# A change to a kernel

A Trainium2 kernel in raw Bass. Each change is traced through the code before it is run; then its result is given, and at the end why.

## The inputs

From the reference program:

~~~python
kernel_name = 'mk_adj_resnorm_d4_adj_r2_b1f5b5'
~~~

The reference program's inputs, by name, type and shape:

~~~text
x: float32 [128, 128, 128]
adj: float32 [128, 128, 128]
nodemask: float32 [128, 128]
L0_gnn_W: float32 [128, 128]
L0_gnn_bias: float32 [128]
L0_gnn_prelu_a: float32 []
L1_gnn_weight: float32 [128, 128]
L1_gnn_bias: float32 [128]
L2_gnn_weight: float32 [5, 128, 128]
L2_gnn_w_ih: float32 [384, 128]
L2_gnn_w_hh: float32 [384, 128]
L2_gnn_b_ih: float32 [384]
L2_gnn_b_hh: float32 [384]
L3_gnn_W1: float32 [5, 128, 256]
L3_gnn_b1: float32 [5, 256]
L3_gnn_W2: float32 [5, 256, 128]
L3_gnn_b2: float32 [5, 128]
L3_gnn_fusion_w: float32 [5]
~~~

## The kernel

This version passes the check below. Parts that the changes do not touch are left out, as marked.

~~~python
from contextlib import ExitStack
import concourse.bass as bass
from concourse import mybir
ALU = mybir.AluOpType
ACT = mybir.ActivationFunctionType
F32 = mybir.dt.float32
BF16 = mybir.dt.bfloat16
F16 = mybir.dt.float16
AX_X = mybir.AxisListType.X
P = 128
EPS = 1e-5
RUNS = [[(0, 25)], [(0, 9)], [(0, 1), (9, 6)], [(6, 3), (12, 3)], [(3, 3), (9, 3)]]
# ... lines 13 to 19 left out
def graph_stack_kernel(nc, x, adj, nodemask, w0, bias0, prelu_a, w1, bias1, gw, w_ih, w_hh,
                       b_ih, b_hh, l3_w1, l3_b1, l3_w2, l3_b2, fusion_w, out):
    B, N, D = x.shape
    L = gw.shape[0]
    G4 = 4
    STEPS_A = B // G4
# ... lines 26 to 31 left out
    ALONE, PIECES = 8, 5
# ... lines 33 to 35 left out
    GC = 16
# ... lines 37 to 52 left out
    with ctx:
        def sem(name):
            return ctx.enter_context(nc.semaphore(name))
        def sb(name, shape, dt=F32, scope=ctx):
            return scope.enter_context(nc.sbuf_tensor(name, shape, dt))
        x2 = sb("x2", [P, B * D])
# ... lines 59 to 61 left out
        alpha = sb("alpha", [P, 1])
# ... lines 63 to 73 left out
        minus = sb("minus", [P, GC])
# ... lines 75 to 83 left out
        psum = ctx.enter_context(nc.psum_tensor("psum", [P, 8 * 512], F32))
        bank = [psum[:, i * 512:(i + 1) * 512] for i in range(8)]
# ... lines 86 to 90 left out
        def part(shape, dt=F32):
# ... lines 92 to 125 left out
        X3 = [sb(f"x3q{i}", [P, QUADS * D]) for i in range(2)]
# ... lines 127 to 133 left out
        prep = pieces(shared, prep0)
        sc_raw = prep((2 * 3 + L) * P)
        wT = prep((3 + L) * P)
        mask_sb = prep(P)
        bias_in = [prep(D) for i in range(2)]
        bias_rest = [prep(D // 2).bitcast(BF16) for i in range(2)]
        prep = pieces(X3[0])
        ones_row = prep(P, rows=1)
        small = prep(P, rows=SMALL)
        w_max, w_min, w_abs = prep(2 * 3 + L), prep(2 * 3 + L), prep(2 * 3 + L)
# ... lines 144 to 150 stand in the diff
        cmp_a = v2[:, 0:sum(SQ)]
# ... lines 152 to 158 stand in the diff
        X1 = [tile(G4 * D) for i in range(4)]
        YT1 = tile(G4 * N)
        WS1 = [tile(G4 * D) for i in range(2)]
        bias_kn = [tile(G4 * D // 2).bitcast(BF16)[0:BIAS_K, :] for i in range(2)]
# ... lines 163 to 165 left out
        MV0, MV1 = [tile(G4 * 2) for i in range(2)], [tile(G4 * 2) for i in range(2)]
        NM1 = [tile(G4) for i in range(2)]
        VE0, VE1 = tile(G4), tile(G4)
        RS0, RS1 = [tile(G4) for i in range(2)], [tile(G4) for i in range(2)]
        assert QUADS * D == G4 * D and N == D
        YB = [sb(f"yb{s}", [P, G4 * D]) for s in range(STREAMS)]
# ... lines 172 to 184 left out
        w_bias = sem("w_bias")
# ... lines 186 to 201 left out
        l3_ld = sem("l3_ld")
        a_ld = [sem(f"a_ld{i}") for i in range(4)]
        a_tadj = sem("a_tadj")
# ... lines 205 to 211 stand in the diff
        a_nmn, a_nm1 = sem("a_nmn"), sem("a_nm1")
        a_x1, a_x2 = sem("a_x1"), sem("a_x2")
        b_lda = [sem(f"b_lda{p}") for p in range(2)]
        b_tr = [sem(f"b_tr{p}") for p in range(2)]
        b_a16, b_sxh, b_sxl, b_h0 = sem("b_a16"), sem("b_sxh"), sem("b_sxl"), sem("b_h0")
# ... lines 217 to 261 left out
        def gth(x):
            l, s, it = x
            return it * STREAMS + (s + 1)
# ... lines 265 to 276 left out
        def halves(t):
            w = G4 * D
            return t[:, 0:w], t[:, w:2 * w]
        def of_group(t, x):
# ... lines 281 to 287 stand in the diff
                first = TURN + 4 + k * REST
                for j in range(first, min(first + REST, TURN + LAST_LAG)):
                    slot(lambda lag: item(j - lag, ROUNDS - 1), (ROUNDS - 1) * TURN + j)
            for k in range(STEPS_C + 2):
# ... lines 292 to 294 left out
                else:
                    step(k, has, rest)
# ... lines 297 to 304 left out
        def by_group(lo, g):
            second = 0 < g < NG - 1
            c = GC * (OFFS[g] - NODES) if second else GC * NODES if g else 0
            return bank[lo + second][:, c:c + GC * SIZES[g]]
# ... lines 309 to 312 left out
        def cols(t, i):
            return t[:, i * P:(i + 1) * P]
# ... lines 315 to 317 left out
        def _(sp):
            def load_a(k):
                if k >= 4:
                    sp.wait_ge(a_xu, k - 3)
                m = k % 4
                sp.dma_start(v4(ADJ[m][:, :]), adj_nm[:, k * G4:(k + 1) * G4, :]).then_inc(a_ld[m], 16)
                sp.dma_start(v4(X0[m][:, :]), x_nm[:, k * G4:(k + 1) * G4, :]).then_inc(a_ld[m], 16)
            load_a(0)
            for i, b in enumerate((bias0, bias1)):
                sp.dma_start(bias_in[i][0:BIAS_K, :], b.partition_broadcast(BIAS_K)).then_inc(w_ld_bias, 16)
            sp.dma_start(alpha[:, :], prelu_a.partition_broadcast(P)).then_inc(w_ld_bias, 16)
# ... lines 329 to 335 left out
            load_a(1)
# ... lines 337 to 341 left out
            load_a(2)
            sp.dma_start(w1_sb[:, :], w1).then_inc(w_ld_w1, 16)
            sp.dma_start(fw[:, :], fusion_w.partition_broadcast(P)).then_inc(w_ld_fw, 16)
            load_a(3)
# ... lines 346 to 355 stand in the diff
                load_a(k)
            n2v = n2[:, :].rearrange("p (q c) -> p q c", c=2 * SLOTS)
# ... lines 358 to 372 left out
            def load_blocks(t):
                if t == AN_AT:
                    sp.wait_ge(l3_v, L3_AN)
# ... lines 376 to 392 left out
            def load_v(i):
                g = i // 2
                if i == 0:
                    sp.wait_ge(l3_v, L3_AN)
# ... lines 397 to 408 left out
            def store_rest(it):
                x = (L - 1, STREAMS - 1, it)
                sp.wait_ge(b_x3, gth(x))
                sp.wait_ge(b_x3h, gth(x))
                g0, g1 = it * STREAMS * G4, (it + 1) * STREAMS * G4
                for lo, hi in ((ROWS_LO, N), (NODES, ROWS_LO)):
                    sp.dma_start(out_nm[lo:hi, g0:g1, :],
                                 x2[lo:hi, g0 * D:g1 * D].rearrange("p (g d) -> p g d", d=D)).then_inc(b_out, 16)
            def slot_b(at, t):
                x = at(-1)
                if x and x[0] == 0 and x[1] < 2:
                    sp.wait_ge(b_a16, gth(x))
                    load_b(x[1] + 2, x[2])
                x = at(0)
                if x:
                    l, s, it = x
                    p = s % 2
                    if l == 2 and s < 2 and not (isinstance(it, int) and it == ROUNDS - 1):
                        sp.wait_ge(b_a16, gth(x) + 2)
                        load_b(s, it + 1)
                    if l == 0 and nth(x) > 2:
                        sp.wait_ge(b_sxl, gth(x))
# ... lines 431 to 447 left out
                if x and x[0] == L - 1:
                    l, s, it = x
                    p = s % 2
                    sp.wait_ge(b_fl, gth(x))
# ... lines 452 to 479 left out
        def _(pool):
# ... lines 481 to 486 left out
            nc.gpsimd.memset(minus[:, :], -1.0).then_inc(w_consts, 1)
# ... lines 488 to 494 left out
            def rstd(mv, ve, rs, n, s_mv, at, s_ve, s_rs):
                pool.wait_ge(s_mv, at)
                nc.gpsimd.tensor_tensor(ve[:, :], mv.rearrange("p (s t) -> p s t", t=2)[:, :, 1],
# ... lines 498 to 539 stand in the diff
                    if i == 0:
                        pool.wait_ge(l3_v, L3_DEG)
                    c0, c1 = i * 4, min(i * 4 + 4, SLOTS)
                    nc.gpsimd.tensor_tensor(dinv[:, c0:c1], deg[:, c0:c1], half[:, 0:c1 - c0], ALU.pow)\
                      .then_inc(l3_pow, 1)
            def zeros(t):
                w = B * SLOTS // ZERO_PARTS
                if 0 <= t - ZERO_M2 < ZERO_POOL:
                    part = t - ZERO_M2
                    if part == 0:
                        pool.wait_ge(a_x1, STEPS_A)
                    nc.gpsimd.memset(m2[:, part * w:(part + 1) * w], 0.0).then_inc(m2_zero, 1)
                if 0 <= t - ZERO_N2 < ZERO_POOL:
                    part = t - ZERO_N2
                    if part == 0:
                        pool.wait_ge(a_x2, STEPS_A)
                    nc.gpsimd.memset(n2[:, part * w:(part + 1) * w], 0.0).then_inc(n2_zero, 1)
            def slot_b(at, t):
                x = at(0)
                if x and x[0] > 0:
                    l, s, it = x
                    pool.wait_ge(b_hth, late(x))
                    nc.gpsimd.tensor_tensor(HT_LO[s % 2], HT[s][:, :], HT_HI[s % 2], ALU.subtract).then_inc(b_htl, 1)
                x = at(16)
                if x and x[0] == L - 1:
                    l, s, it = x
                    wait_apart(pool, b_ym, gth(x))
                    nc.gpsimd.tensor_tensor(YB[s][:, :], YB[s][:, :], of_group(x2, x), ALU.add).then_inc(b_y, 1)
                x = at(4)
                if x and x[0] == L - 1:
                    l, s, it = x
                    hi, lo = halves(FTP[s % 2])
                    pool.wait_ge(b_fh, gth(x))
                    nc.gpsimd.tensor_tensor(lo, HT[s][:, :], hi, ALU.subtract).then_inc(b_fl, 1)
                x = at(13)
                if x and x[0] == L - 1:
                    l, s, it = x
                    wait_apart(pool, b_ye, gth(x))
                    nc.gpsimd.tensor_tensor(v4(YB[s][:, :]), v4(YB[s][:, :]),
                                            maskT[:, bass.ds(it * (STREAMS * G4) + s * G4, G4)].unsqueeze(2)
                                            .to_broadcast([P, G4, D]), ALU.mult).then_inc(b_ym, 1)
                x = at(1)
                if x and x[0] == 0:
# ... lines 583 to 585 left out
                    nc.gpsimd.tensor_tensor(HT[s][:, :], HT_HI[s % 2], HT_LO[s % 2], ALU.add).then_inc(b_h0, 1)
                x = at(7)
                if x and x[0] == L - 1:
# ... lines 589 to 593 left out
                    nc.gpsimd.tensor_tensor(YB[s][:, :], hi, lo, ALU.add).then_inc(b_ye, 1)
# ... lines 595 to 600 left out
                if x:
# ... lines 602 to 605 left out
                    if l == 0:
                        pool.wait_ge(b_h0, gth(x))
                    nc.gpsimd.tensor_tensor(ZH[s % 2][:, :], ZW[s % 2][:, :], HT[s][:, :], ALU.mult).then_inc(b_zh, 1)
                x = at(19)
                if x and x[0] == L - 1:
                    l, s, it = x
                    pool.wait_ge(w_twice, 4)
                    pool.wait_ge(b_mv, gth(x))
                    nc.gpsimd.tensor_scalar(VEB[s][:, :], MVB[s][:, 1:2 * G4:2], twice_s[:, 0:1], twice_b[:, 0:1],
                                            ALU.mult, ALU.add).then_inc(b_ve, 1)
                    pool.wait_ge(b_ve, gth(x))
                    nc.gpsimd.tensor_tensor(RSB[s][:, :], VEB[s][:, :], half[:, 0:G4], ALU.pow).then_inc(b_rs, 1)
                    pool.wait_ge(b_rs, gth(x))
                    nc.gpsimd.tensor_tensor(NMB[s][:, :], MVB[s][:, 0:2 * G4:2], RSB[s][:, :], ALU.mult)\
                      .then_inc(b_nmn, 1)
                    pool.wait_ge(b_nmn, gth(x))
                    nc.gpsimd.tensor_tensor(NMB[s][:, :], NMB[s][:, :], minus[:, 0:G4], ALU.mult).then_inc(b_nm, 1)
            run_b(slot_b)
            def step_c(k, has, rest):
                if has(2):
                    pool.wait_ge(c_mvq, k - 1)
                    nc.gpsimd.tensor_tensor(VEQ[0:QN, :], MVQ[0:QN, 1:2 * QUADS:2], eps[0:QN, 0:QUADS], ALU.add)\
# ... lines 628 to 630 left out
                      .then_inc(c_rsq, 1)
                rest(k)
            run_c(step_c, slot_b)
# ... lines 634 to 656 stand in the diff
                if has(5):
                    wait_apart(act, a_nm1, k - 4)
                    p = (m - 5) % 2
                    for i in range(G4):
                        last = nc.scalar.activation(x2[:, bass.ds(((k - 5) * G4 + i) * D, D)],
                                                    cols(WS1[p], i), ACT.Identity,
                                                    bias=NM1[p][:, i:i + 1], scale=RS1[p][:, i:i + 1])
                    last.then_inc(a_x2, 1)
            def first_x():
                act.wait_ge(a_x2, 2)
                for s in range(2):
                    nc.scalar.activation(halves(X_OF[s])[0], of_group(x2, (0, s, 0)), ACT.Copy, scale=UP_H)\
                      .then_inc(b_sxh, 1)
            def message_weights(some):
                for l in some:
                    act.wait_ge(w_prod, l + 1)
                    nc.scalar.activation(wx_hi[:, l * GATE:(l + 1) * GATE], bank[5 + l % 3][:, 0:GATE], ACT.Copy)\
                      .then_inc(w_hi, 1)
            def weights(k):
                if k == 1:
                    act.wait_ge(w_tr, 1)
                    nc.scalar.activation(maskT[:, :], bank[5][:, 0:P], ACT.Copy, scale=1.0 / UP_H).then_inc(w_ev, 1)
                    nc.scalar.activation(smallT[:, :], bank[5][:, 2 * P:2 * P + SMALL], ACT.Copy).then_inc(w_ev, 1)
# ... lines 680 to 682 left out
                if k == 3:
                    act.wait_ge(w_tr, 2)
                    nc.scalar.activation(wT[:, 0:3 * P], bank[6][:, 0:3 * P], ACT.Copy).then_inc(w_ev, 1)
                    nc.scalar.activation(wT[:, 7 * P:8 * P], bank[6][:, 3 * P:4 * P], ACT.Copy).then_inc(w_ev, 1)
                    nc.scalar.activation(wT[:, 3 * P:7 * P], bank[5][:, :], ACT.Copy).then_inc(w_ev, 1)
                    nc.scalar.activation(wh_hi[:, :], bank[7][:, 0:3 * P], ACT.Copy).then_inc(w_hi, 1)
# ... lines 689 to 696 left out
            def apply_x2(g, some):
                p = g % 2
                wait_apart(act, a_nm1, g + 1)
                for i in some:
                    last = nc.scalar.activation(x2[:, (g * G4 + i) * D:(g * G4 + i + 1) * D], cols(WS1[p], i),
                                                ACT.Identity, bias=NM1[p][:, i:i + 1], scale=RS1[p][:, i:i + 1])
                if G4 - 1 in some:
                    last.then_inc(a_x2, 1)
            apply_x2(ALONE - 5, range(G4))
            def piece_a(part, k, m, has):
# ... lines 707 to 718 stand in the diff
                    nc.scalar.activation(ADJT[m][:, :], a_bank(3, k)[:, :], ACT.Copy).then_inc(a_adjT, 1)
                if part == 4 and has(0):
                    act.wait_ge(a_y0, k + 1)
                    nc.scalar.activation(YT0[:, :], a_bank(4, k)[:, :], ACT.Copy).then_inc(a_yT0, 1)
# ... lines 723 to 737 left out
            def slot_b(at, t):
                x = at(2)
                if x:
# ... lines 741 to 744 left out
                    nc.scalar.activation(PT_HI[s % 2][:, :], P_B, ACT.Copy, scale=UP_P / UP_H).then_inc(b_ph, 1)
# ... lines 746 to 754 left out
                if x and x[0] > 0:
# ... lines 756 to 760 left out
                    if l == 1 and s < 2:
                        act.wait_ge(b_h0, gth(x) + 2)
                    nc.scalar.activation(HT_HI[s % 2], HT[s][:, :], ACT.Copy).then_inc(b_hth, 1)
                x = at(4)
                if x and x[0] == L - 1:
                    l, s, it = x
                    if gth(x) == GROUPS - 1:
# ... lines 768 to 776 left out
                if x:
# ... lines 778 to 780 left out
                    nc.scalar.activation(RT[s % 2][:, :], R_B, ACT.Sigmoid,
                                         bias=brz[:, 0:1], scale=unscale[:, 0:1]).then_inc(b_r, 1)
                if a and a[0] in (2, 3) and a[3](4):
                    apply_x2(a[1] - 4, (0, 1) if a[0] == 2 else (2, 3))
                x = at(-12)
                if x and x[0] == 0 and x[1] < 2 and x[2] > 0:
                    l, s, it = x
                    reach(act, b_at, nth(x) - TURN)
                    reach(act, b_ye, gth(x) - 6)
                    nc.scalar.activation(halves(X_OF[s])[0], of_group(x2, x), ACT.Copy, scale=UP_H).then_inc(b_sxh, 1)
                x = at(-1)
                if x and x[0] == 0 and x[1] >= 2:
                    l, s, it = x
                    reach(act, b_at, nth(x) - STREAMS)
                    nc.scalar.activation(halves(X_OF[s])[0], of_group(x2, x), ACT.Copy, scale=UP_H).then_inc(b_sxh, 1)
                x = at(21)
                if x and x[0] == L - 1:
                    l, s, it = x
                    wait_apart(act, b_nm, gth(x))
                    for i in range(G4 // 2):
                        last = nc.scalar.activation(
                            x2[:, bass.ds(it * (STREAMS * G4 * D) + (s * G4 + i) * D, D)], cols(YB[s], i),
                            ACT.Identity, bias=NMB[s][:, i:i + 1], scale=RSB[s][:, i:i + 1])
                    last.then_inc(b_x3h, 1)
                x = at(2)
                if x:
# ... lines 807 to 809 left out
                    nc.scalar.activation(ZW[s % 2][:, :], Z_B, ACT.Sigmoid,
                                         bias=brz[:, 1:2], scale=unscale[:, 1:2]).then_inc(b_z, 1)
# ... lines 812 to 814 left out
            def step_c(k, has, rest):
# ... lines 816 to 832 left out
                if has(1):
# ... lines 834 to 836 left out
                    for g in range(NG):
                        c = OFFS[g] - NODES
                        nc.scalar.activation(oa[:, :, :, c:c + SIZES[g]] if g else ov, slots2(2, g), ACT.Relu,
                                             bias=nwb2[:, g:g + 1], scale=nw[:, g:g + 1]).then_inc(c_ro, 1)
# ... lines 841 to 847 left out
        def _(dve):
# ... lines 849 to 857 left out
            def apply(dst, tile, mv, rs, n, s_rs, at, s_out):
                dve.wait_ge(s_rs, at)
                for i in range(n):
                    last = nc.vector.tensor_scalar(dst(i), tile[:, i * D:(i + 1) * D], mv[:, 2 * i:2 * i + 1],
                                                   rs[:, i:i + 1], ALU.subtract, ALU.mult)
                last.then_inc(s_out, 1)
# ... lines 864 to 899 left out
            def bias_parts(i):
                r0, r1, r2 = 0, BIAS_ROWS, 2 * BIAS_ROWS
                b, rest, kn = bias_in[i], bias_rest[i], bias_kn[i]
                def four(t, lo, hi):
                    return t[lo:hi, 0:D].unsqueeze(1).to_broadcast([hi - lo, G4, D])
                nc.vector.tensor_copy(v4(kn[r0:r1, :]), four(b, r0, r1)).then_inc(w_bias, 1)
                nc.vector.tensor_copy(rest[0:BIAS_K, :], b[0:BIAS_K, :]).then_inc(w_bias, 1)
                dve.wait_ge(w_bias, 7 * i + 2)
                nc.vector.tensor_tensor(b[0:BIAS_K, :], b[0:BIAS_K, :], rest[0:BIAS_K, :], ALU.subtract)\
                  .then_inc(w_bias, 1)
                dve.wait_ge(w_bias, 7 * i + 3)
                nc.vector.tensor_copy(v4(kn[r1:r2, :]), four(b, r1, r2)).then_inc(w_bias, 1)
                nc.vector.tensor_copy(rest[r2:BIAS_K, :], b[r2:BIAS_K, :]).then_inc(w_bias, 1)
                dve.wait_ge(w_bias, 7 * i + 5)
                nc.vector.tensor_tensor(v4(kn[r2:BIAS_K, :]), four(b, r2, BIAS_K), four(rest, r2, BIAS_K),
# ... lines 915 to 921 stand in the diff
                ins.then_inc(w_v, 1)
                dve.wait_ge(w_v, count[0])
# ... lines 924 to 928 left out
            def gate_biases():
                dve.wait_ge(w_ev, 2)
                link(nc.vector.tensor_tensor(brz[:, :], bih[:, 0:2], bhh[:, 0:2], ALU.add))
# ... lines 932 to 938 left out
            def message_weights(some):
                for l in some:
                    dve.wait_ge(w_hi, l + 2)
                    sl = slice(l * GATE, (l + 1) * GATE)
                    nc.vector.tensor_tensor(wx_lo[:, sl], bank[5 + l % 3][:, 0:GATE], wx_hi[:, sl],
                                            ALU.subtract).then_inc(w_lo, 1)
# ... lines 945 to 953 left out
            def normalised(i):
# ... lines 955 to 977 left out
                if i == 3:
# ... lines 979 to 981 left out
                    nc.vector.tensor_tensor(deg[:, :], deg[:, :], deg0[:, :], ALU.add).then_inc(l3_v, 1)
                    dve.wait_ge(l3_v, L3_DEG)
                    nc.vector.tensor_scalar(deg0[:, :], deg0[:, :], -1.0, 1.0, ALU.mult, ALU.add).then_inc(l3_v, 1)
                if i == L3_AGAIN:
                    dve.wait_ge(l3_v, 7)
                    dve.wait_ge(l3_pow, L3_POWS)
# ... lines 988 to 997 left out
                if i == L3_AGAIN + 4:
                    dve.wait_ge(l3_v, 11)
                    for g in range(NG):
                        d = dinv[:, OFFS[g]:OFFS[g] + SIZES[g]]
# ... lines 1002 to 1024 stand in the diff
                    p = (m - 3) % 2
                    norm(WS1[p], ST1, MV1[p], G4, a_w1, k - 2, a_bs1, a_mv1)
            def first_x():
                for s in range(2):
                    hi, lo = halves(X_OF[s])
                    dve.wait_ge(b_sxh, s + 1)
                    nc.vector.scalar_tensor_tensor(lo, of_group(x2, (0, s, 0)), UP_H, hi, ALU.mult, ALU.subtract)\
                      .then_inc(b_sxl, 1)
            def first_adjacency():
                for s in range(2):
                    dve.wait_ge(b_lda[s], 16)
                    nc.vector.tensor_scalar(A16[s][:, :], ADJR[s][:, :], 0.0, None, ALU.not_equal).then_inc(b_a16, 1)
            def weights(k):
# ... lines 1038 to 1046 left out
                if k == 4:
                    dve.wait_ge(w_hi, 1)
                    nc.vector.tensor_tensor(wh_lo[:, :], bank[7][:, 0:3 * P], wh_hi[:, :],
                                            ALU.subtract).then_inc(w_lo, 1)
                    message_weights((0, 1))
                if k == 5:
# ... lines 1053 to 1061 stand in the diff
                    p = m % 2
                    norm(WS1[p], ST1, MV1[p], G4, a_w1, k - 3, a_bs1, a_mv1)
# ... lines 1064 to 1089 stand in the diff
                    l, s, it = x
                    wait_apart(dve, b_y, gth(x))
                    for i in range(G4):
                        last = nc.vector.bn_stats(STB[s][:, 6 * i:6 * i + 6], cols(YB[s], i))
                    last.then_inc(b_bs, 1)
                x = at(22)
                if x and x[0] == L - 1:
                    l, s, it = x
                    wait_apart(dve, b_rs, gth(x))
                    for i in range(G4 // 2, G4):
                        last = nc.vector.tensor_scalar(
                            x2[:, bass.ds(it * (STREAMS * G4 * D) + (s * G4 + i) * D, D)], cols(YB[s], i),
                            MVB[s][:, 2 * i:2 * i + 1], RSB[s][:, i:i + 1], ALU.subtract, ALU.mult)
# ... lines 1103 to 1111 left out
                if x:
                    l, s, it = x
                    dve.wait_ge(b_z, nth(x))
                    dve.wait_ge(b_n, nth(x))
                    nc.vector.scalar_tensor_tensor(C_B, ZW[s % 2][:, :], 1.0, C_B, ALU.subtract, ALU.mult)\
                      .then_inc(b_q, 1)
# ... lines 1118 to 1124 stand in the diff
                    l, s, it = x
                    dve.wait_ge(b_r, nth(x))
                    dve.wait_ge(b_hn, nth(x))
                    nc.vector.scalar_tensor_tensor(RT[s % 2][:, :], N_B, bhn[:, 0:1], RT[s % 2][:, :],
                                                   ALU.add, ALU.mult).then_inc(b_t1, 1)
                x = at(4)
                if x:
# ... lines 1132 to 1134 left out
                    nc.vector.scalar_tensor_tensor(HT[s][:, :], C_B, UP_H, ZH[s % 2][:, :],
                                                   ALU.mult, ALU.add).then_inc(b_h, 1)
                x = at(3)
                if x:
# ... lines 1139 to 1141 left out
                    nc.vector.tensor_tensor(RT[s % 2][:, :], I_B, RT[s % 2][:, :], ALU.add).then_inc(b_t2, 1)
                x = at(18)
                if x and x[0] == L - 1:
                    l, s, it = x
                    wait_apart(dve, b_bs, gth(x))
# ... lines 1147 to 1150 left out
                if x:
                    l, s, it = x
                    dve.wait_ge(b_ph, nth(x))
                    nc.vector.scalar_tensor_tensor(PT_LO[s % 2][:, :], P_B, UP_P / UP_H, PT_HI[s % 2][:, :],
                                                   ALU.mult, ALU.subtract).then_inc(b_pl, 1)
                for lag, some in ((-10, (0, 1)), (0, (2, 3))):
                    x = at(lag)
                    if x and x[0] == 0 and x[1] in some and (x[1] >= 2 or x[2] > 0):
                        l, s, it = x
                        hi, lo = halves(X_OF[s])
                        dve.wait_ge(b_sxh, gth(x))
# ... lines 1162 to 1172 left out
            def step_c(k, has, rest):
                if has(2):
# ... lines 1175 to 1177 left out
                    for done, (n0, cnt, at) in enumerate(ADDS):
                        if done == ADDS_FREE:
                            dve.wait_ge(c_add, (k - 2) * len(ADDS) + done)
                        nc.vector.tensor_tensor(ov[:, :, n0:n0 + cnt], ov[:, :, n0:n0 + cnt],
                                                oa[:, :, at:at + cnt], ALU.add).then_inc(c_add, 1)
# ... lines 1183 to 1220 left out
        def _(pe):
# ... lines 1222 to 1230 left out
            def weights(k):
                if k == 0:
                    pe.wait_ge(w_bias, 6)
                    pe.wait_ge(w_ld_w0, 16)
                if k == 1:
# ... lines 1236 to 1240 left out
                    nc.tensor.transpose(bank[6][0:1, 0:P], w_top[:, :], ident[:, :]).then_inc(w_topp, 1)
                if k == 2:
                    pe.wait_ge(w_bias, 13)
                    pe.wait_ge(w_ld_w1, 16)
                    pe.wait_ge(w_sc, W_TOP + 1)
                    mm(bank[6][:, 0:1], ones_row[:, :], top_all[:, :], start=True, stop=True).then_inc(w_topp, 1)
                if k == 3:
                    pe.wait_ge(w_sc, W_SCALED)
                    pe.wait_ge(w_ev, 2)
                    for g in range(3):
                        nc.tensor.transpose(bank[6][:, g * P:(g + 1) * P], cols(sc_raw, g), ident[:, :])
                        nc.tensor.transpose(bank[7][:, g * P:(g + 1) * P], cols(sc_raw, 3 + g), ident[:, :])
                    for l in range(L):
                        dst = bank[5][:, l * P:(l + 1) * P] if l < 4 else bank[6][:, 3 * P:4 * P]
                        last = nc.tensor.transpose(dst, cols(sc_raw, 6 + l), ident[:, :])
# ... lines 1256 to 1263 left out
            def four(dst, lhs, rhs, signal, bias=None):
                if bias is not None:
                    mm(dst[:, :], ones_k, bias, start=True, stop=False)
                for i in range(G4):
                    last = mm(cols(dst, i), lhs(i), rhs(i), start=bias is None, stop=bias is None or i == G4 - 1)
                last.then_inc(signal, 1)
            def step_a(k, m, has):
# ... lines 1271 to 1277 stand in the diff
                    if has(1):
                        pe.wait_ge(a_adjT, k)
                    for i in range(G4):
                        last = nc.tensor.transpose(cols(bank[0], i), cols(ADJ[m], i), ident[:, :])
                    last.then_inc(a_tadj, 1)
                if has(3):
                    mp = (m - 3) % 4
                    pe.wait_ge(a_x1, k - 2)
                    four(bank[3], lambda i: cols(X1[mp], i), lambda i: cols(ADJT[mp], i), a_y1)
                if has(0):
                    pe.wait_ge(a_adjT, k + 1)
                    four(bank[1], lambda i: cols(X0[m], i), lambda i: cols(ADJT[m], i), a_y0)
                if has(3):
                    pe.wait_ge(a_yT1, k - 2)
                    if has(4):
                        pe.wait_ge(a_w1, k - 3)
                    four(bank[4], lambda i: cols(YT1, i), lambda i: w1_sb[:, :], a_z1, bias_kn[1])
            pe.wait_ge(w_ident, 2)
            pe.wait_ge(w_consts, 5)
            run_a(pe, step_a, weights)
            def piece_a(part, k, m, has):
                dst = a_bank(part, k)
# ... lines 1300 to 1328 stand in the diff
                pe.wait_ge(c_ldx[k % 4], 16 * G4 * (k // 4 + 1))
                w4 = G4 * SLOTS
                for q in range(QUADS):
                    c = q % 2 * w4
                    last = mm(bank[2 + q // 2][:, c:c + w4], X3Q[k % 4][0:QN, q * D:(q + 1) * D],
# ... lines 1334 to 1340 left out
            def slot_b(at, t):
                x = at(2)
                if x:
                    l, s, it = x
# ... lines 1345 to 1351 stand in the diff
                        pe.wait_ge(b_hth, late(x))
                    reach(pe, b_r, n - 1)
                    hi_passes(R_B, wh_hi, wh_lo, 0, HT_HI[p], True)
# ... lines 1355 to 1357 left out
                    if l == 0:
                        pe.wait_ge(b_a16, gth(x))
                        pe.wait_ge(b_sxl, gth(x))
# ... lines 1361 to 1363 left out
                    for h, half in enumerate(halves(X_OF[s] if l == 0 else HNP[p])):
                        for i in range(G4):
                            last = mm(cols(P_B, i), cols(half, i), cols(A16[s], i), start=h == 0 and i == 0,
# ... lines 1367 to 1396 left out
            def step_c(k, has):
# ... lines 1398 to 1425 left out
                if has(1):
                    pe.wait_ge(c_tn, k)
                    for i in range(PAIRS):
                        c = i % (PAIRS // 2) * W2
                        last = mm(bank[2 + i // (PAIRS // 2)][:, c:c + W2], TN[0:W2, i * P:(i + 1) * P],
# ... lines 1431 to 1451 left out
ADDS = [(0, 9, 0), (9, 6, 10), (0, 1, 9), (6, 3, 16), (12, 3, 19), (3, 3, 22), (9, 3, 25)]
ADDS_FREE = 2
# ... lines 1454 to 1460 stand in the diff
ZERO_PARTS, ZERO_POOL = 8, 4
ZERO_M2, ZERO_N2 = 128, 140
# ... lines 1463 to 1487 left out
~~~

## The check

Each version is built for the chip and then run in the instruction-level simulator with its race detector on. The run must end, and the outputs must be finite and agree with the reference within bounds. A version can fail by a data race, a semaphore race, a deadlock, NaN or inf, wrong values, a read of memory that it has not written, or a refusal by the build. The simulator fills memory that was never written with NaN and refuses most reads of bytes that still belong to an earlier tile.

## Change 1, to the kernel above

~~~diff
--- before.py
+++ after.py
@@ -144,7 +144,7 @@
         w_top, top_all, top_bc = prep(1), prep(1, rows=1), prep(1)
         bound, scale_x, scale_h = prep(3), prep(3), prep(3)
         fw, fmx, fsum = prep(NG), prep(1), prep(1)
-        nalpha = prep(1)
+        rest = prep(1)
         prep = pieces(v1)
         adj25 = prep(NODES * NODES)
         deg, deg0, dinv = prep(SLOTS), prep(SLOTS), prep(SLOTS)
@@ -152,7 +152,7 @@
         tile = pieces(m2)
         ADJ = [tile(G4 * N) for i in range(4)]
         X0 = [tile(G4 * D) for i in range(4)]
-        YT0, UP, UN = tile(G4 * N), tile(G4 * D), tile(G4 * D)
+        YT0 = tile(G4 * N)
         WS0 = [tile(G4 * D) for i in range(2)]
         tile = pieces(n2)
         ADJT = [tile(G4 * N) for i in range(4)]
@@ -205,7 +205,7 @@
         a_adjT = sem("a_adjT")
         a_y0, a_yT0, a_z0 = sem("a_y0"), sem("a_yT0"), sem("a_z0")
         a_y1, a_yT1, a_z1 = sem("a_y1"), sem("a_yT1"), sem("a_z1")
-        a_up, a_un, a_xu, a_w0 = sem("a_up"), sem("a_un"), sem("a_xu"), sem("a_w0")
+        a_up, a_xu, a_w0 = sem("a_up"), sem("a_xu"), sem("a_w0")
         a_w1 = sem("a_w1")
         a_bs0, a_mv0, a_ve0, a_rs0 = sem("a_bs0"), sem("a_mv0"), sem("a_ve0"), sem("a_rs0")
         a_bs1, a_mv1, a_ve1, a_rs1 = sem("a_bs1"), sem("a_mv1"), sem("a_ve1"), sem("a_rs1")
@@ -281,7 +281,7 @@
             l, s, it = x
             return t[:, bass.ds(it * (STREAMS * G4 * D) + s * G4 * D, G4 * D)]
         def a_bank(part, k):
-            return bank[4 + ((k - ALONE) * PIECES + part) % 2]
+            return bank[5] if part == 1 else bank[7] if part == 0 and k == ALONE else bank[4]
         N_B, I_B, P_B, R_B, Z_B, C_B = bank[0], bank[1], bank[2], bank[3], bank[6], bank[7]
         def run_c(step, slot=None):
             def rest(k):
@@ -346,10 +346,12 @@
             def load_b(s, it):
                 q = it * STREAMS + s
                 sp.dma_start(v4(ADJR[s % 2][:, :]), adj_nm[:, bass.ds(q * G4, G4), :]).then_inc(b_lda[s % 2], 16)
-            for k in range(4, ALONE):
+            for k in range(4, ALONE - 2):
                 load_a(k)
             for s in range(2):
                 load_b(s, 0)
+            for k in range(ALONE - 2, ALONE):
+                load_a(k)
             sp.dma_start(adj25[:, :].rearrange("s (i j) -> s i j", i=NODES),
                          adj[:, 0:NODES, 0:NODES]).then_inc(w_ld_a25, 16)
             for k in range(ALONE, ALONE + 2):
@@ -498,42 +500,39 @@
                                         eps[:, 0:n], ALU.add).then_inc(s_ve, 1)
                 pool.wait_ge(s_ve, at)
                 nc.gpsimd.tensor_tensor(rs, ve[:, :], half[:, 0:n], ALU.pow).then_inc(s_rs, 1)
+            def second_scale(k, p):
+                rstd(MV1[p][:, :], VE1, RS1[p][:, :], G4, a_mv1, k - 3, a_ve1, a_rs1)
+                nc.gpsimd.tensor_tensor(NM1[p][:, :], MV1[p][:, 0:2 * G4:2], minus[:, 0:G4], ALU.mult)\
+                  .then_inc(a_nmn, 1)
+                pool.wait_ge(a_rs1, k - 3)
+                pool.wait_ge(a_nmn, k - 3)
+                nc.gpsimd.tensor_tensor(NM1[p][:, :], NM1[p][:, :], RS1[p][:, :], ALU.mult)\
+                  .then_inc(a_nm1, 1)
+            def first_scale(k, p):
+                rstd(MV0[p][:, :], VE0, RS0[p][:, :], G4, a_mv0, k - 1, a_ve0, a_rs0)
+            def apply_x1(k, m, p):
+                pool.wait_ge(a_rs0, k - 1)
+                for i in range(G4):
+                    last = nc.gpsimd.tensor_scalar(cols(X1[(m - 2) % 4], i), cols(WS0[p], i),
+                                                   MV0[p][:, 2 * i:2 * i + 1], RS0[p][:, i:i + 1],
+                                                   ALU.subtract, ALU.mult)
+                last.then_inc(a_x1, 1)
             def step_a(k, m, has):
                 p = m % 2
-                if has(1):
-                    pool.wait_ge(a_up, k)
-                    if has(3):
-                        pool.wait_ge(a_x1, k - 2)
-                    nc.gpsimd.tensor_tensor(WS0[(m - 1) % 2][:, :], UP[:, :], X0[(m - 1) % 4][:, :], ALU.add)\
-                      .then_inc(a_xu, 1)
                 if has(2):
-                    rstd(MV0[p][:, :], VE0, RS0[p][:, :], G4, a_mv0, k - 1, a_ve0, a_rs0)
+                    first_scale(k, p)
+                    apply_x1(k, m, p)
                 if has(4):
-                    rstd(MV1[p][:, :], VE1, RS1[p][:, :], G4, a_mv1, k - 3, a_ve1, a_rs1)
-                    nc.gpsimd.tensor_tensor(NM1[p][:, :], MV1[p][:, 0:2 * G4:2], minus[:, 0:G4], ALU.mult)\
-                      .then_inc(a_nmn, 1)
-                    pool.wait_ge(a_rs1, k - 3)
-                    pool.wait_ge(a_nmn, k - 3)
-                    nc.gpsimd.tensor_tensor(NM1[p][:, :], NM1[p][:, :], RS1[p][:, :], ALU.mult)\
-                      .then_inc(a_nm1, 1)
+                    second_scale(k, p)
             run_a(pool, step_a, lambda k: None)
             def piece_a(part, k, m, has):
                 p = m % 2
                 if part == 0 and has(4):
-                    rstd(MV1[p][:, :], VE1, RS1[p][:, :], G4, a_mv1, k - 3, a_ve1, a_rs1)
-                    nc.gpsimd.tensor_tensor(NM1[p][:, :], MV1[p][:, 0:2 * G4:2], minus[:, 0:G4], ALU.mult)\
-                      .then_inc(a_nmn, 1)
-                    pool.wait_ge(a_rs1, k - 3)
-                    pool.wait_ge(a_nmn, k - 3)
-                    nc.gpsimd.tensor_tensor(NM1[p][:, :], NM1[p][:, :], RS1[p][:, :], ALU.mult)\
-                      .then_inc(a_nm1, 1)
+                    second_scale(k, p)
                 if part == 1 and has(2):
-                    rstd(MV0[p][:, :], VE0, RS0[p][:, :], G4, a_mv0, k - 1, a_ve0, a_rs0)
-                if part == 2 and has(1):
-                    pool.wait_ge(a_up, k)
-                    pool.wait_ge(a_x1, k - 2)
-                    nc.gpsimd.tensor_tensor(WS0[(m - 1) % 2][:, :], UP[:, :], X0[(m - 1) % 4][:, :], ALU.add)\
-                      .then_inc(a_xu, 1)
+                    first_scale(k, p)
+                if part == 2 and has(2):
+                    apply_x1(k, m, p)
             def degrees(t):
                 i = t // PIECES * 2 + t % PIECES - 3 - 2 * POW_AT
                 if t % PIECES >= 3 and 0 <= i < L3_POWS:
@@ -634,23 +633,17 @@
         @block.scalar
         def _(act):
             def step_a(k, m, has):
-                if has(1):
-                    act.wait_ge(a_z0, k)
-                    if has(2):
-                        act.wait_ge(a_xu, k - 1)
-                    nc.scalar.activation(UP[:, :], bank[2][:, :], ACT.Relu).then_inc(a_up, 1)
                 if has(0):
                     act.wait_ge(a_tadj, k + 1)
                     if has(4):
                         act.wait_ge(a_y1, k - 3)
                     nc.scalar.activation(ADJT[m][:, :], bank[0][:, :], ACT.Copy).then_inc(a_adjT, 1)
+                if has(1):
+                    act.wait_ge(a_xu, k)
+                    nc.scalar.activation(bank[2][:, :], bank[2][:, :], ACT.Relu).then_inc(a_up, 1)
                 if has(3):
                     act.wait_ge(a_y1, k - 2)
                     nc.scalar.activation(YT1[:, :], bank[3][:, :], ACT.Copy).then_inc(a_yT1, 1)
-                if has(1):
-                    if has(2):
-                        act.wait_ge(a_w0, k - 1)
-                    nc.scalar.activation(UN[:, :], bank[2][:, :], ACT.Relu, scale=-1.0).then_inc(a_un, 1)
                 if has(0):
                     act.wait_ge(a_y0, k + 1)
                     nc.scalar.activation(YT0[:, :], bank[1][:, :], ACT.Copy).then_inc(a_yT0, 1)
@@ -707,12 +700,9 @@
                 if part == 0 and has(3):
                     act.wait_ge(a_y1, k - 2)
                     nc.scalar.activation(YT1[:, :], a_bank(0, k)[:, :], ACT.Copy).then_inc(a_yT1, 1)
-                if part == 1 and has(1):
-                    act.wait_ge(a_z0, k)
-                    act.wait_ge(a_xu, k - 1)
-                    nc.scalar.activation(UP[:, :], a_bank(1, k)[:, :], ACT.Relu).then_inc(a_up, 1)
-                    act.wait_ge(a_w0, k - 1)
-                    nc.scalar.activation(UN[:, :], a_bank(1, k)[:, :], ACT.Relu, scale=-1.0).then_inc(a_un, 1)
+                if part == 2 and has(1):
+                    act.wait_ge(a_xu, k)
+                    nc.scalar.activation(a_bank(1, k)[:, :], a_bank(1, k)[:, :], ACT.Relu).then_inc(a_up, 1)
                 if part == 3 and has(0):
                     act.wait_ge(a_tadj, k + 1)
                     act.wait_ge(a_y1, k - 3)
@@ -915,7 +905,7 @@
                                         ALU.subtract).then_inc(w_bias, 1)
             dve.wait_ge(w_ld_bias, 16 * 3)
             bias_parts(0)
-            nc.vector.tensor_scalar(nalpha[:, :], alpha[:, :], -1.0, None, ALU.mult).then_inc(w_bias, 1)
+            nc.vector.tensor_scalar(rest[:, :], alpha[:, :], -1.0, 1.0, ALU.mult, ALU.add).then_inc(w_bias, 1)
             count = [0]
             def link(ins):
                 count[0] += 1
@@ -1002,23 +992,30 @@
                         last = nc.vector.tensor_tensor(an[g], an[g],
                                                        d.unsqueeze(2).to_broadcast([P, SIZES[g], SIZES[g]]), ALU.mult)
                     last.then_inc(l3_v, 1)
+            def sloped(k, m, z):
+                dve.wait_ge(a_z0, k)
+                if k >= 3:
+                    dve.wait_ge(a_x1, k - 2)
+                nc.vector.scalar_tensor_tensor(WS0[(m - 1) % 2][:, :], z[:, :], alpha[:, 0:1],
+                                               X0[(m - 1) % 4][:, :], ALU.mult, ALU.add).then_inc(a_xu, 1)
+            def bent(k, m, u):
+                dve.wait_ge(a_up, k)
+                dve.wait_ge(w_bias, 7)
+                nc.vector.scalar_tensor_tensor(WS0[(m - 1) % 2][:, :], u[:, :], rest[:, 0:1],
+                                               WS0[(m - 1) % 2][:, :], ALU.mult, ALU.add).then_inc(a_w0, 1)
+            def second_sum(k, m, z):
+                p = (m - 3) % 2
+                dve.wait_ge(a_z1, k - 2)
+                if k >= 5:
+                    dve.wait_ge(a_x2, k - 4)
+                nc.vector.tensor_tensor(WS1[p][:, :], z[:, :], X1[(m - 3) % 4][:, :], ALU.add).then_inc(a_w1, 1)
             def step_a(k, m, has):
                 if has(1):
-                    dve.wait_ge(a_un, k)
-                    dve.wait_ge(a_xu, k)
-                    nc.vector.scalar_tensor_tensor(WS0[(m - 1) % 2][:, :], UN[:, :], nalpha[:, 0:1],
-                                                   WS0[(m - 1) % 2][:, :], ALU.mult, ALU.add).then_inc(a_w0, 1)
-                if has(2):
-                    p = m % 2
-                    apply(lambda i: cols(X1[(m - 2) % 4], i), WS0[p], MV0[p], RS0[p], G4, a_rs0, k - 1, a_x1)
+                    sloped(k, m, bank[2])
                 if has(3):
-                    p = (m - 3) % 2
-                    dve.wait_ge(a_z1, k - 2)
-                    if has(5):
-                        dve.wait_ge(a_x2, k - 4)
-                    nc.vector.tensor_tensor(WS1[p][:, :], bank[4][:, :], X1[(m - 3) % 4][:, :], ALU.add)\
-                      .then_inc(a_w1, 1)
+                    second_sum(k, m, bank[4])
                 if has(1):
+                    bent(k, m, bank[2])
                     p = (m - 1) % 2
                     norm(WS0[p], ST0, MV0[p], G4, a_w0, k, a_bs0, a_mv0)
                 if has(3):
@@ -1053,9 +1050,8 @@
                     message_weights((2, 3))
                 if k == 6:
                     message_weights((4,))
+                    first_adjacency()
                     first_x()
-                if k == 7:
-                    first_adjacency()
             run_a(dve, step_a, weights)
             def piece_a(part, k, m, has):
                 if part == 0 and has(4) and k > ALONE:
@@ -1064,26 +1060,12 @@
                 if part == 1 and has(2) and k > ALONE:
                     p = m % 2
                     norm(WS0[p], ST0, MV0[p], G4, a_w0, k - 1, a_bs0, a_mv0)
+                if part == 2 and has(1):
+                    sloped(k, m, a_bank(1, k))
                 if part == 3 and has(3):
-                    p = (m - 3) % 2
-                    dve.wait_ge(a_z1, k - 2)
-                    dve.wait_ge(a_x2, k - 4)
-                    nc.vector.tensor_tensor(WS1[p][:, :], a_bank(2, k)[:, :], X1[(m - 3) % 4][:, :], ALU.add)\
-                      .then_inc(a_w1, 1)
-                if part >= 3 and has(2):
-                    p = m % 2
-                    dve.wait_ge(a_rs0, k - 1)
-                    for i in (0, 1) if part == 3 else (2, 3):
-                        last = nc.vector.tensor_scalar(cols(X1[(m - 2) % 4], i), cols(WS0[p], i),
-                                                       MV0[p][:, 2 * i:2 * i + 1], RS0[p][:, i:i + 1],
-                                                       ALU.subtract, ALU.mult)
-                    if part == 4:
-                        last.then_inc(a_x1, 1)
+                    second_sum(k, m, a_bank(2, k))
                 if part == 4 and has(1):
-                    dve.wait_ge(a_un, k)
-                    dve.wait_ge(a_xu, k)
-                    nc.vector.scalar_tensor_tensor(WS0[(m - 1) % 2][:, :], UN[:, :], nalpha[:, 0:1],
-                                                   WS0[(m - 1) % 2][:, :], ALU.mult, ALU.add).then_inc(a_w0, 1)
+                    bent(k, m, a_bank(1, k))
             def slot_b(at, t):
                 x = at(18)
                 if x and x[0] == L - 1:
@@ -1118,7 +1100,7 @@
                 a = piece_of(t)
                 if a:
                     piece_a(*a)
-                if t % PIECES == 2 and t >= L3_FROM:
+                if t % PIECES == L3_FROM % PIECES and t >= L3_FROM:
                     normalised(t // PIECES - L3_FROM // PIECES)
                 x = at(3)
                 if x:
@@ -1271,7 +1253,7 @@
                 if has(1):
                     pe.wait_ge(a_yT0, k)
                     if has(2):
-                        pe.wait_ge(a_un, k - 1)
+                        pe.wait_ge(a_w0, k - 1)
                     four(bank[2], lambda i: cols(YT0, i), lambda i: w0_sb[:, :], a_z0, bias_kn[0])
                 if has(0):
                     pe.wait_ge(a_ld[m], (k - m) * 8 + 32)
@@ -1300,29 +1282,30 @@
                 if part == 0 and has(3):
                     mp = (m - 3) % 4
                     pe.wait_ge(a_x1, k - 2)
-                    if k == ALONE:
+                    if has(1):
+                        pe.wait_ge(a_yT0, k)
+                    else:
                         pe.wait_ge(a_w1, k - 3)
-                    if not has(1):
-                        pe.wait_ge(a_un, STEPS_A)
-                        pe.wait_ge(a_w1, k - 4)
                     four(dst, lambda i: cols(X1[mp], i), lambda i: cols(ADJT[mp], i), a_y1)
                 if part == 1 and has(1):
                     pe.wait_ge(a_yT0, k)
+                    pe.wait_ge(a_w0, k - 1)
                     if k == ALONE:
                         pe.wait_ge(w_lo, L)
                     four(dst, lambda i: cols(YT0, i), lambda i: w0_sb[:, :], a_z0, bias_kn[0])
                 if part == 2 and has(3):
                     pe.wait_ge(a_yT1, k - 2)
+                    if k == ALONE:
+                        pe.wait_ge(a_w1, k - 3)
                     four(dst, lambda i: cols(YT1, i), lambda i: w1_sb[:, :], a_z1, bias_kn[1])
                 if part == 3 and has(0):
                     pe.wait_ge(a_ld[m], k // 4 * 32 + 32)
-                    pe.wait_ge(a_un, k)
+                    pe.wait_ge(a_w1, k - 2)
                     for i in range(G4):
                         last = nc.tensor.transpose(cols(dst, i), cols(ADJ[m], i), ident[:, :])
                     last.then_inc(a_tadj, 1)
                 if part == 4 and has(0):
                     pe.wait_ge(a_adjT, k + 1)
-                    pe.wait_ge(a_w1, k - 2)
                     four(dst, lambda i: cols(X0[m], i), lambda i: cols(ADJT[m], i), a_y0)
             W2 = 2 * SLOTS
             def support(k):
@@ -1345,7 +1328,7 @@
                     p, n = s % 2, nth(x)
                     if n == 1:
                         pe.wait_ge(w_lo, L + 1)
-                        pe.wait_ge(a_un, ALONE - 1)
+                        pe.wait_ge(a_w0, ALONE - 1)
                     if l == 0:
                         pe.wait_ge(b_tr[p], turned(x))
                     else:
@@ -1454,7 +1437,7 @@
 TT_ON_ACT, TT_ON_DVE = (0, 4), (1, 2, 3)
 SHARED = 12288
 BIAS_ROWS, BIAS_K = 32, 96
-L3_FROM, L3_DEG, L3_AN, L3_POWS = 22, 6, 12, 14
+L3_FROM, L3_DEG, L3_AN, L3_POWS = 23, 6, 12, 14
 POW_AT = 8
 L3_AGAIN = 12
 AN_AT = 106
~~~

### Trace

1. The diff, hunk by hunk.
- `nalpha` becomes `rest` (one column of `X3[0]`). `UP` and `UN` leave `m2`, so `WS0` moves down. `a_un` is removed.
- `a_bank`: part 1 uses bank 5; part 0 at k=8 uses bank 7; the rest use bank 4.
- SP: `load_b` moves ahead of `load_a(6)` and `load_a(7)`.
- Pool: `a_xu` add removed; `apply_x1` added, incrementing `a_x1`.
- ACT: adjacency copy first, then an in-place Relu in PSUM (`a_up`). UN removed.
- DVE: `rest` = 1 - alpha; `sloped` (`a_xu`), `bent` (`a_w0`), `second_sum` (`a_w1`); `first_adjacency` at k=6; `normalised` one slot later (`L3_FROM` 23).
- PE: waits on `a_un` become `a_w0`, and bank waits are rearranged.

2. Arithmetic. `sloped` forms alpha·z + x and `bent` adds (1-alpha)·relu(z). For z>0 this is z + x, for z<0 alpha·z + x. That is PReLU plus the residual, in fp32. The values close.

3. Is `rest` shadowed? `b, rest, kn` is local to `bias_parts`, `def rest(k)` to `run_c`, and in `step_c` it is a parameter. `bent` sees the tensor. `w_bias` counts 1..6 in `bias_parts(0)` and then 7 for `rest`; `bent` waits for 7, and `bias_parts(1)` still starts from 7·1. `alpha` is covered by `w_ld_bias` 48 on the same engine.

4. Operand legality. `sloped` and `bent` each take one PSUM tensor, one SBUF tensor and an SBUF pointer scalar. The Trainium skill's PSUM page lets VectorE take at most one PSUM tensor input, and ScalarE write 4-byte elements there. The in-place Relu is fp32. Pool's `tensor_scalar` touches only SBUF: X1, WS0, MV0, RS0. All are legal.

5. Bank 2 in `step_a`, at k=1, 2, 6. PE z0 gives `a_z0`=k; `sloped` reads and gives `a_xu`=k; ACT waits `a_xu>=k`, rewrites and gives `a_up`=k; `bent` waits for that and gives `a_w0`=k. The next z0 waits `a_w0>=k-1`. At k=2 that is 1, item 0 done; at k=6 it is 5. No two engines meet in the bank.

6. WS0 and X0. At k=3 `sloped` writes WS0[0], last read by Pool for item 0; `dve.wait_ge(a_x1, k - 2)` asks for 1, which Pool gives at step 2. k=6 asks for 4, items 0 to 3. `load_a(4)` needs `a_xu>=1`: item 0's `sloped` is done, and z0 implies YT0, y0 and the transposes of ADJ[0]. Closed.

7. X1, MV0 and RS0. Pool at k=6 writes X1[0] (item 4), previously item 0. Its `a_mv0>=5` comes from DVE step 5, after `second_sum` of item 0 at step 3, which waited on z1 and so on y1. MV0 is rewritten only after `sloped` has waited on `a_x1`. RS0 for item k-2 was read for item k-4; `a_mv0>=k-1` follows `sloped(k-1)`, which waited `a_x1>=k-3`. The read after write on Pool has `pool.wait_ge(a_rs0, k - 1)`.

8. Does step k make a cycle? ACT's adjacency copy needs only PE. Relu needs `a_xu`, the first DVE item. PE's y1 needs `a_x1>=k-2` from Pool step k-1, which needs `a_mv0>=k-2` from DVE step k-2. `second_sum` needs z1 and `a_x2>=k-4`, given at the end of ACT step k, whose `a_nm1>=k-4` comes from Pool step k-1. ACT reaches it without `bent(k)`. No cycle.

9. `first_x` at DVE k=6 waits for ACT, which needs `a_x2>=2`, given in ACT step 6 after Relu(6), so after `a_xu`=6. That holds if `run_a` issues the step before `weights`. The line is left out. The other order would be a cycle; this stays open.

10. Bank 4 in the pieces. Part 0 (k>8) overwrites y0, guarded by `a_yT0>=k`. At k=STEPS_A+1 `has(1)` is false, the last contents are z1, and `a_w1>=k-3` covers them. Part 2 overwrites y1 after `a_yT1>=k-2`. At k=8 it instead overwrites step 7's z1 of item 4, and `a_w1>=5` guards that. Part 3 overwrites z1 after `a_w1>=k-2`; part 4 overwrites the transposes after `a_adjT>=k+1`. Every reader is covered.

11. Bank 5: z0 waits `a_w0>=k-1`; at k=8 also `w_lo>=L`, which includes message weight 3 (count 1+4=5, against L=5 from `gw.shape[0]`). Covered.

12. Bank 7 at k=8. Its earlier readers are `wh_hi`/`wh_lo` and message weight 2, the latter on DVE at k=5. PE waits `a_x1>=6`, which needs `a_mv0>=6` from DVE step 6, after that read. ACT's copy preceded `w_hi`, which DVE waited on. Afterwards ACT reads y1 at k=8 part 0. C_B's first writer is not printed; it belongs to a later slot.

13. Bank 2 handover to P_B. `bent(7)` is the last reader. `first_adjacency` now comes before it, as `first_x` already did, so `b_a16` no longer implies it and `b_sxl` does not either. The guard is `pe.wait_ge(a_w0, ALONE - 1)` = 7, printed ahead of the R and P matmuls, and part 1 at k=8 also asks for `a_w0>=7`. Lines 1355 to 1357 are left out; nothing printed puts P_B in an earlier slot.

14. Same-slot waits. ACT part 2 waits for DVE part 2, and PE part 3 waits for DVE part 3. DVE first waits on `b_z` and `b_n` of an older item. A cycle needs ACT to issue that tanh after its piece, or PE to produce its inputs after the piece. P_B is printed before any PE piece. The tanh and the ACT call stand in left-out lines, so nothing printed closes a cycle.

15. Pool part 2 at k: `a_rs0>=k-1` comes from Pool part 1, fed by DVE's norm at part 1 of `bent(k-1)` in the previous part 4. `sloped` at part 2 needs `a_x1>=k-2`, given at Pool part 2 of k-1. PE's part 0 y1 needs the same value. Closed.

16. Clearing `m2`. Pool waits `a_x1>=STEPS_A`, its own signal now; it rests on `a_mv0` of the last item, so on `bent`, `sloped`, z0 and the bn reads. ACT's share of the clearing is left out.

17. SP. `load_b` now follows `load_a(5)`, so only `a_xu>=2` precedes it instead of 4. Where ADJR lies is left out. `first_adjacency` waits `b_lda` 16, and SP reaches that without DVE step 6.

18. L3. `t % 5 == 3`, t>=23, and 23//5 is still 4: the indices hold and each falls one slot later. i=3 is at t=38, before Pool's powers at 43; i=12 at 83 has its waits; i=16 at 103 comes before `AN_AT` 106, which waits anyway.

19. Weighing. No printed line gives a fault. The riskiest new access is the in-place Relu in the bank between two DVE reads, closed by `act.wait_ge(a_xu, k)` and `dve.wait_ge(a_up, k)`. What remains is a cycle or an overlap in left-out lines (steps 9, 14, 17). The forecast is a pass.

Verdict before the run: it passes the check (chance of passing: 75 in 100).

### Result

The version failed with a data race.

~~~text
RaceCondition: Single-core race (core 0)
READ(x2) without proper synchronization with prior op WRITE(x2) which is Activation instruction #51, but this READ is only synchronized with Activation instructions through #50.
Prior Instruction I-3142 : ACT Activation wait:S[a_nm1]>=3 out=[dt.float32@x2_set+1024:[[16384, 128], [1, 128]]] in=[dt.float32@n2_set+4608:[[6784, 128], [1, 128]], dt.float32@x3q1_set+80:[[512, 128], [1, 1]], dt.float32@x3q1_set+104:[[512, 128], [1, 1]], 0] func=ActivationFunctionType.Identity 
Current Instruction I-3156 : ACT Activation out=[dt.float16@shared_set+18432:[[24576, 128], [1, 512]]] in=[dt.float32@x2_set+1024:[[16384, 128], [1, 512]], 0, 64, 0] func=ActivationFunctionType.Copy  update:S[b_sxh]++1
~~~

## Trying a fix

I-3156 reads 512 columns of `x2` from 1024, group 2: stream 2's copy at `at(-1)`. I-3142 wrote columns there in ACT step k=7, its wait being `a_nm1>=3`. Queue order alone does not complete that write. Before the change, PE part 0 at k=8 waited `a_w1>=5`; DVE's sum behind it had waited `a_x2>=3`, so ACT's `a_y1>=6` proved the write. The change put `a_yT0>=8` there, signalled just before I-3142, and moved `a_w1` to part 2; #50 is likely that YT0 copy. ACT needs proof that its own group is written: `a_x2>=gth(x)`, counted per group. Waiting at the reader also serves stream 3, whose group 3 comes from `apply_x2(ALONE - 5, ...)`. The lag -12 copies likewise name no `a_x2`; they get the same wait.

~~~diff
--- before.py
+++ after.py
@@ -778,4 +778,5 @@
                     reach(act, b_at, nth(x) - TURN)
                     reach(act, b_ye, gth(x) - 6)
+                    act.wait_ge(a_x2, gth(x))
                     nc.scalar.activation(halves(X_OF[s])[0], of_group(x2, x), ACT.Copy, scale=UP_H).then_inc(b_sxh, 1)
                 x = at(-1)
@@ -783,4 +784,5 @@
                     l, s, it = x
                     reach(act, b_at, nth(x) - STREAMS)
+                    act.wait_ge(a_x2, gth(x))
                     nc.scalar.activation(halves(X_OF[s])[0], of_group(x2, x), ACT.Copy, scale=UP_H).then_inc(b_sxh, 1)
                 x = at(21)
~~~

Group 2 is the third increment of `a_x2`, and `gth` gives 3 for stream 2, so the copy now waits for the write itself. The counted writes stand earlier in ACT's own queue, so no cycle is likely; later increments follow on the same engine. DVE's reads follow through `b_sxh`. The main risk is another ordering that the removed ACT waits on `a_z0` or `a_w0` supplied and that this first race hid. Chance of passing: 69 in 100.

The patched version passed the check.

The run bears out the `at(-1)` diagnosis; the patched version was not run on a chip. The wait cures the reported race, since it names the group's own writes, and keeps every part of the change. The wait at lag -12 had no failure of its own and was not tested alone, so its need is not proven. The printed lines show one other place to mend: PE's part 0, where putting back `if k == ALONE: pe.wait_ge(a_w1, k - 3)` would carry the order for group 2 again. That was not tried.

## Why change 1 failed

The rule, that program order between two ScalarE activations is no synchronisation, comes from the message. Before the change the order was borrowed: `if k == ALONE: pe.wait_ge(a_w1, k - 3)` carried it from DVE. The Trainium skill's VectorE page measures stale reads between adjacent operations and says one intervening DVE op removes them. Here other activations intervene on ScalarE, so harm on a chip is unsettled.

The trace in hindsight. No step followed x2 from the phase A writers to its ACT readers in `slot_b`. Step 10 met the moved wait, "At k=8 it instead overwrites step 7's z1 of item 4, and `a_w1>=5` guards that", and judged it only as a bank guard. What else the wait had carried at part 0 was not asked.

The printed code gave a clue: `first_x` opens with `act.wait_ge(a_x2, 2)`, which covers groups 0 and 1, while the `x[1] >= 2` branch copies `of_group(x2, x)` with no `a_x2` wait of its own.

Step 19 named the wrong riskiest access: the in-place Relu was not reported. Its "No printed line gives a fault" was false, and so was its claim that what remained was a cycle or an overlap in left-out lines: the moved wait and the unguarded copy are both printed. The bank counts of steps 5, 10 and 11 recount correctly.

To carry over. When a change moves, swaps or removes a semaphore wait, list every semaphore value it carried transitively, and recheck every access on any engine that took its order from that wait, same-engine reads of earlier writes included, not only the buffer the wait seems to guard.
